# A change to a kernel

A Trainium2 kernel in Tile for eight cores. Each change is traced through the code before it is run; then its result is given, and at the end why.

## The inputs

From the reference program:

~~~python
kernel_name = 'mk_decoder_preln_d1_seqx_r2_f0b5b6'
~~~

The reference program's inputs, by name, type and shape, before any split over the cores:

~~~text
x: bfloat16 [2, 2048, 512]
ctx_1024: bfloat16 [2, 77, 512]
L0_attn_W_q: bfloat16 [512, 512]
L0_attn_W_k: bfloat16 [512, 512]
L0_attn_W_v: bfloat16 [512, 512]
L0_attn_W_o: bfloat16 [512, 512]
L0_ffn_weights: bfloat16 [512, 512]
L0_ffn_scale: bfloat16 [512]
L0_ffn_bias: bfloat16 [512]
~~~

## The kernel

This version passes the check below. Parts that the changes do not touch are left out, as marked.

~~~python
import ml_dtypes
import numpy as np
import concourse.bass as bass
from concourse import mybir
B, S, D, H, DK, FC = 2, 2048, 512, 16, 32, 77
# ... lines 6 to 14 stand in the diff
        "x": ("core_a", None, None),
        "ctx_1024": ("core_a", None, None),
        "L0_attn_W_q": heads,
        "L0_attn_W_k": heads,
        "L0_attn_W_v": heads,
    }
def _tables():
    inv = 1.0 / 10000.0 ** (np.arange(0, DK, 2, dtype=np.float32) / DK)
# ... lines 23 to 29 left out
class Clock:
    LAT = 0.2
# ... lines 32 to 34 left out
    def op(self, eng, cost, ready=0.0):
        start = max(self.t[eng], ready + self.LAT)
        self.t[eng] = start + cost
        return self.t[eng]
    def pe(self, cols, mode, ready=0.0):
        start = max(self.t["pe"] + (0.11 if mode != self.mode else 0.0), ready + self.LAT)
        self.mode = mode
        self.t["pe"] = start + cols / 1950.0
        return self.t["pe"]
def kernel(tc, ins, outs):
    nc = tc.nc
    bf, f32, f16 = mybir.dt.bfloat16, mybir.dt.float32, mybir.dt.float16
# ... lines 47 to 50 left out
    ck = Clock()
# ... lines 52 to 59 left out
    tok0 = nc.sync.snap((pid_sp % 4) * 128)
    tok0s = nc.sync.snap((pid_sp % 4) * 64)
    with (
        tc.manual_schedule(engines={ET.PE, ET.Activation, ET.DVE, ET.Pool, ET.SP}),
        tc.sbuf_pool(name="const", bufs=1) as cp,
        tc.sbuf_pool(name="xin", bufs=2) as xp,
# ... lines 66 to 76 stand in the diff
        cmat = cp.tile([128, 256], bf, name="cmat")
        ident, pswap = cmat[:, 0:128], cmat[:, 128:256]
        wraw = {nm: cp.tile([128, 512], bf, name=f"w{nm}") for nm in ("q", "k", "v")}
        A_.preload_act_table_set("natural_log_exp_and_others")
        def load_w(nm):
            nc.sync.dma_start(out=wraw[nm][:], in_=ins[f"L0_attn_W_{nm}"][:, :])
        for n in range(4):
            nc.sync.dma_start(out=xg[0][:, n, :], in_=x[0, n * 128 : (n + 1) * 128, :])
            if n == 0:
                nc.sync.dma_start(out=cmat[:], in_=cst_d[:, :])
        load_w("q")
        load_w("k")
        nc.sync.dma_start(out=rope[0][:], in_=rope_d[0])
        load_w("v")
        for grp in range(1, 4):
            nc.sync.dma_start(
                out=xg[grp][:],
                in_=x[0, grp * 512 : (grp + 1) * 512, :].rearrange("(n p) d -> p n d", p=128),
            )
            nc.sync.dma_start(out=rope[grp][:], in_=rope_d[grp])
        wo_raw = cp.tile([128, 4, 512], bf, name="wo_raw")
        nc.sync.dma_start(out=wo_raw[:], in_=ins["L0_attn_W_o"][:, :].rearrange("(n p) d -> p n d", p=128))
        wf_raw = cp.tile([128, 4, 512], bf, name="wf_raw")
        nc.sync.dma_start(out=wf_raw[:], in_=ins["L0_ffn_weights"][:, :].rearrange("(n p) d -> p n d", p=128))
        ctx_sb = cp.tile([FC, 512], bf, name="ctx_sb")
        nc.sync.dma_start(out=ctx_sb[:], in_=ctx[0, :, :])
        fscale = cp.tile([128, 4], bf, name="fscale")
        with nc.allow_non_contiguous_dma("small per-row scale"):
            nc.sync.dma_start(out=fscale[:], in_=ins["L0_ffn_scale"][:].rearrange("(n p) -> p n", p=128))
# ... lines 106 to 112 stand in the diff
            nc.sync.dma_start(out=t[:], in_=x[0, bass.ds(off + grp * 512 + qo, n), :])
            xown.append(t)
        dummy = cp.tile([128, 512], bf, name="dummy")
        V_.memset(dummy[:], 0.5)
        epsc = cp.tile([128, 1], f32, name="epsc")
        V_.memset(epsc[:], EPS)
        ones = cp.tile([128, 32], bf, name="ones")
# ... lines 120 to 140 stand in the diff
        rs = [cp.tile([128, 4], f32, name=f"rs{grp}") for grp in range(4)]
        def stats(grp, lo, hi):
            st = wp.tile([128, 2, 6], f32, name="st")
            for n in range(lo, hi):
# ... lines 145 to 171 stand in the diff
                V_.tensor_scalar(t[:], xg[grp][:, n, :], mv[grp][:, n, 0:1], rs[grp][:, n : n + 1], ALU.subtract, ALU.mult)
            else:
                G_.tensor_scalar(t[:], xg[grp][:, n, :], rs[grp][:, n : n + 1], nb[grp][:, n : n + 1], ALU.mult, ALU.add)
            xh[grp, n] = t
        def neg_mean_rstd(grp, lo, hi):
            G_.tensor_tensor(out=nb[grp][:, lo:hi], in0=mv[grp][:, lo:hi, 0], in1=rs[grp][:, lo:hi], op=ALU.mult)
            G_.tensor_scalar(nb[grp][:, lo:hi], nb[grp][:, lo:hi], -1.0, 0.0, ALU.mult, ALU.add)
        def group_rstd(grp, lo, hi):
            ve = wp.tile([128, 4], f32, name="ve")
# ... lines 181 to 283 stand in the diff
            yield e, 512
            p2 = mps.tile([128, 512], f32, name="m")
            T_.matmul(p2[:], pswap, ps[:], start=True, stop=True)
# ... lines 287 to 365 stand in the diff
                yield 0.0, 512
                ps = mps.tile([128, 4, 128], bf, name="m")
                for m in range(4):
                    T_.transpose(ps[:, m, :], wo_raw[:, m, g * 128 : (g + 1) * 128], ident)
                ck.pe(512, "f")
                evac_t(woT[:, g, :], ps[:].rearrange("p a b -> p (a b)"), 512)
            late["woT"] = woT
        def wf_task():
            sg = bp.tile([128, 4, 512], bf, name="xg")
            sm = cp.tile([128, 4], f32, name="sgm")
            fs = cp.tile([128, 4], f32, name="fs32")
            V_.tensor_copy(fs[:], fscale[:])
            for n in range(4):
                V_.tensor_scalar(sg[:, n, :], wf_raw[:, n, :], 0.0, 2.0, ALU.is_ge, ALU.mult)
                ck.op("dve", 0.33)
                if n % 2:
                    yield ck.t["dve"], 0
            for n in range(4):
                V_.tensor_reduce(out=sm[:, n : n + 1], in_=sg[:, n, :], axis=mybir.AxisListType.X, op=ALU.add)
                ck.op("dve", 0.65)
                yield ck.t["dve"], 0
            V_.tensor_scalar(sm[:], sm[:], 1.0 / 512.0, None, ALU.mult)
            for n in range(4):
                V_.tensor_scalar(sg[:, n, :], sg[:, n, :], sm[:, n : n + 1], fs[:, n : n + 1], ALU.subtract, ALU.mult)
                e = ck.op("dve", 0.33)
                if n % 2:
                    yield ck.t["dve"], 0
            wfT = bp.tile([128, 4, 512], bf, name="xg")
            for dt in range(4):
                yield e, 512
                ps = mps.tile([128, 4, 128], bf, name="m")
                for n in range(4):
                    T_.transpose(ps[:, n, :], sg[:, n, dt * 128 : (dt + 1) * 128], ident)
                ck.pe(512, "f")
                evac_t(wfT[:, dt, :], ps[:].rearrange("p a b -> p (a b)"), 512)
            late["wfT"] = wfT
        def ctx_task():
            cm = cp.tile([FC, 1], f32, name="cm")
            cc = w1.tile([FC, 512], bf, name="cc")
            V_.tensor_reduce(out=cm[:], in_=ctx_sb[:], axis=mybir.AxisListType.X, op=ALU.add)
            V_.tensor_scalar(cm[:], cm[:], 1.0 / 512.0, None, ALU.mult)
            V_.tensor_scalar(cc[:], ctx_sb[:], cm[:, 0:1], None, ALU.subtract)
            yield ck.op("dve", 1.2), 512
            cT = cp.tile([128, 4, FC], bf, name="cT")
            ps = mps.tile([128, 4, 128], bf, name="m")
            for dt in range(4):
                T_.transpose(ps[:, dt, 0:FC], cc[:, dt * 128 : (dt + 1) * 128], ident[0:FC, 0:FC])
# ... lines 413 to 418 stand in the diff
            m = wp.tile([128, 2], f32, name="lmv")
            V_.bn_aggr(m[:n], st[:n])
            e = ck.op("dve", 0.75)
            r = wp.tile([128, 1], f32, name="lrs")
            ve = wp.tile([128, 1], f32, name="lve")
            G_.tensor_scalar(ve[:n], m[:n, 1:2], 1.0, EPS, ALU.mult, ALU.add)
# ... lines 425 to 431 stand in the diff
            xt = wp.tile([128, 4, 128], bf, name="lxt")
            if final:
# ... lines 434 to 453 stand in the diff
            if final:
                A_.activation(x1[:n], wo[:n], AF.Copy)
                r, er = row_rstd(wo[:n], n)
# ... lines 457 to 483 stand in the diff
                e = ck.op("act", 0.15, e)
                V_.tensor_scalar(u[:n], u[:n], 1.0, None, ALU.add)
# ... lines 486 to 502 stand in the diff
            if final:
                A_.activation(x2[:n], op[:n], AF.Copy)
                r, er = row_rstd(op[:n], n)
# ... lines 506 to 530 stand in the diff
                cc.wait_inc(cc.sems[0], 16, acquire=[ev[:]])
# ... lines 532 to 582 stand in the diff
                if new:
                    active.append(a)
# ... lines 585 to 692 stand in the diff
~~~

## The check

Each version is built for the chip and then run in the instruction-level simulator with its race detector on. The run must end, and the outputs must be finite and agree with the reference within bounds. A version can fail by a data race, a semaphore race, a deadlock, NaN or inf, wrong values, a read of memory that it has not written, or a refusal by the build. The simulator fills memory that was never written with NaN and refuses most reads of bytes that still belong to an earlier tile. Tile gives a tile its slot at its first write; tiles of one tag take their slots in the order in which the code first writes them, while other ready work may be reordered; a deadlock over slots is found when the kernel is built.

## Change 1, to the kernel above

~~~diff
--- before.py
+++ after.py
@@ -6,9 +6,13 @@
 EPS = 1e-5
 GELU_A = 0.044715
 GELU_C = 1.5957691216057308
-NPT = 18
-CHUNKS = ((0, 0, 512), (1, 0, 512), (2, 0, 512), (3, 0, 256), (3, 256, 256))
-LAST = len(CHUNKS) - 1
+NPT = 14
+NQ = 256
+XCH = ((0, 0, 512), (1, 0, 512), (2, 0, 512), (3, 0, 256), (3, 256, 256))
+OWNER = {0: (0, 0), 1: (0, 256), 2: (1, 0), 3: (1, 256), 4: (2, 0), 5: (2, 256), 6: (3, 0), 7: (4, 0)}
+LAST = len(XCH) - 1
+BLOCKS = [(0, (0, 1)), (1, (0, 1)), (0, (2, 3)), (1, (2, 3)), (2, (0, 1, 2, 3)), (3, (0, 1, 2, 3))]
+BLOCKS += [(c, (4, 5)) for c in range(4)] + [(c, (6, 7)) for c in range(4)] + [(c, tuple(range(8))) for c in range(4, 8)]
 def input_shard_spec():
     heads = (("core_b", "hbm"), None)
     return {
@@ -66,11 +70,13 @@
         tc.sbuf_pool(name="work", bufs=2) as wp,
         tc.sbuf_pool(name="once", bufs=1) as w1,
         tc.sbuf_pool(name="big", bufs=4) as bp,
+        tc.sbuf_pool(name="od", bufs=2) as odp,
         tc.sbuf_pool(name="pt", bufs=NPT) as pp,
-        tc.psum_pool(name="sps", bufs=2) as sps,
         tc.psum_pool(name="ops", bufs=1) as ops,
-        tc.psum_pool(name="mps", bufs=2) as mps,
+        tc.psum_pool(name="mps", bufs=1) as mps,
     ):
+        sps_pool = tc.psum_pool(name="sps", bufs=2)
+        sps = sps_pool.__enter__()
         V_, A_, G_, T_ = nc.vector, nc.scalar, nc.gpsimd, nc.tensor
         xg = [bp.tile([128, 4, 512], bf, name="xg") for grp in range(4)]
         rope = [cp.tile([128, 2, 512], f16, name=f"rope{grp}") for grp in range(4)]
@@ -106,7 +112,7 @@
         biasb = cp.tile([128, 512], bf, name="biasb")
         nc.sync.dma_start(out=biasb[:], in_=ins["L0_ffn_bias"][:].unsqueeze(0).to_broadcast([128, 512]))
         xown = []
-        for j, (grp, qo, nq) in enumerate(CHUNKS):
+        for j, (grp, qo, nq) in enumerate(XCH):
             n = nq // 4
             t = cp.tile([n, 512], bf, name=f"xown{j}")
             off = tok0 if n == 128 else tok0s
@@ -120,21 +126,14 @@
         V_.memset(ones[:], 1.0)
         neghalf = cp.tile([128, 4], f32, name="neghalf")
         G_.memset(neghalf[:], -0.5)
-        masks, zero1 = [], cp.tile([128, 1], f32, name="zero1")
-        G_.memset(zero1[:], 0.0)
-        for m in range(2):
-            t = cp.tile([128, 1], f32, name=f"mask{m}")
-            for r in range(4):
-                G_.memset(t[32 * r : 32 * r + 32, :], 1.0 if r % 2 == m else 0.0)
-            masks.append(t)
-        wtile = ops.tile([128, 2, 512], f32, name="O")
+        wtile = ops.tile([128, 2, NQ], f32, name="O")
         def warm(n):
             for _ in range(n):
-                T_.matmul(wtile[:, 0, :], dummy[:, 0:128], dummy[:], start=True, stop=True)
+                T_.matmul(wtile[:].rearrange("p a b -> p (a b)"), dummy[:, 0:128], dummy[:], start=True, stop=True)
         warm(8)
         xT = [cp.tile([128, 4, 512], bf, name=f"xT{grp}") for grp in range(4)]
         KT = [cp.tile([128, 512], bf, name=f"K{g}") for g in range(4)]
-        QZ = [[cp.tile([128, 512], bf, name=f"Q{p}_{g}") for p in range(2)] for g in range(4)]
+        QT = [cp.tile([128, 512], bf, name=f"Q{g}") for g in range(4)]
         V = [cp.tile([128, 4, 128], bf, name=f"V{grp}") for grp in range(4)]
         mv = [cp.tile([128, 4, 2], f32, name=f"mv{grp}") for grp in range(4)]
         nb = [cp.tile([128, 4], f32, name=f"nb{grp}") for grp in range(4)]
@@ -145,27 +144,20 @@
                 V_.bn_stats(st[:, n - lo, :], xg[grp][:, n, :])
             for n in range(lo, hi):
                 V_.bn_aggr(mv[grp][:, n, :], st[:, n - lo, :])
-        def masked(eng, dst, src, m, sl=slice(0, 512)):
-            eng.tensor_scalar(dst[:, sl], src, masks[m][:, 0:1], zero1[:, 0:1], ALU.mult, ALU.add)
         wT = {}
         def wtrans(nm):
-            if nm == "v":
-                ps = mps.tile([128, 4, 128], bf, name="m")
-                for dt in range(4):
-                    T_.transpose(ps[:, dt, :], wraw[nm][:, dt * 128 : (dt + 1) * 128], ident)
-                t = cp.tile([128, 4, 128], bf, name="wTv")
-            else:
-                ps = sps.tile([128, 4, 256], f32, name="s")
-                for dt in range(4):
-                    T_.matmul(ps[:, dt, :], wraw[nm][:, dt * 128 : (dt + 1) * 128], cmat[:], start=True, stop=True)
-                t = cp.tile([128, 4, 256], bf, name=f"wT{nm}")
-            wT[nm] = t
-            return ps, t
+            ps = sps.tile([128, 3, 512], f32, name="s")
+            v = ps[:, 0:2, :].rearrange("p a b -> p (a b)").rearrange("p (d n) -> p d n", n=256)
+            for dt in range(4):
+                T_.matmul(v[:, dt, :], wraw[nm][:, dt * 128 : (dt + 1) * 128], cmat[:], start=True, stop=True)
+            wT[nm] = cp.tile([128, 4, 256], bf, name=f"wT{nm}")
+            return v, wT[nm]
         def ln_exp(grp, lo, hi):
             lv = wp.tile([128, 4], f32, name="lv")
             A_.activation(lv[:, lo:hi], mv[grp][:, lo:hi, 1], AF.Ln, bias=epsc[:, 0:1])
             A_.activation(rs[grp][:, lo:hi], lv[:, lo:hi], AF.Exp, scale=-0.5)
         xh = {}
+        st23 = cp.tile([128, 2, 6], f32, name="st23")
         def normalise_x(eng, grp, n):
             t = wp.tile([128, 512], bf, name=f"xh{n % 2}")
             if eng is V_:
@@ -181,103 +173,73 @@
             G_.tensor_scalar(ve[:, lo:hi], mv[grp][:, lo:hi, 1], 1.0, EPS, ALU.mult, ALU.add)
             G_.tensor_tensor(out=rs[grp][:, lo:hi], in0=ve[:, lo:hi], in1=neghalf[:, lo:hi], op=ALU.pow)
             neg_mean_rstd(grp, lo, hi)
-        def xtrans(grp, n):
-            ps = mps.tile([128, 4, 128], bf, name="m")
-            for dt in range(4):
-                T_.transpose(ps[:, dt, :], xh[grp, n][:, dt * 128 : (dt + 1) * 128], ident)
-            return ps
-        def evac_x(eng, ps, grp, n):
-            dst = xT[grp][:, :, n * 128 : (n + 1) * 128]
-            if eng is A_:
-                A_.activation(dst, ps[:], AF.Copy)
-            else:
-                V_.tensor_copy(dst, ps[:])
-        stats(0, 0, 2)
-        stats(0, 2, 4)
-        psq, tq = wtrans("q")
-        warm(2)
-        psk, tk = wtrans("k")
-        warm(3)
-        ln_exp(0, 0, 2)
-        ln_exp(0, 2, 4)
-        for n in range(3):
-            normalise_x(V_, 0, n)
-        neg_mean_rstd(0, 3, 4)
-        normalise_x(G_, 0, 3)
-        A_.activation(tq[:], psq[:], AF.Copy)
-        A_.activation(tk[:], psk[:], AF.Copy)
-        for n in range(2):
-            evac_x(V_, xtrans(0, n), 0, n)
-            warm(1)
-        for n in range(2, 4):
-            evac_x(A_, xtrans(0, n), 0, n)
-        asum = cp.tile([128, 2, 2], f32, name="asum")
-        junk = w1.tile([128, 512], f32, name="lr")
-        def act_stats(grp, n):
-            A_.activation(junk[:], xg[grp][:, n, :], AF.Copy, accum_out=asum[:, 0, n : n + 1])
-            A_.activation(junk[:], xg[grp][:, n, :], AF.Square, accum_out=asum[:, 1, n : n + 1])
-        def finish_act_stats(grp):
-            mean, var = mv[grp][:, 0:2, 0], mv[grp][:, 0:2, 1]
-            V_.tensor_scalar(mean, asum[:, 0, :], 1.0 / 512.0, None, ALU.mult)
-            msq = wp.tile([128, 2], f32, name="msq")
-            V_.tensor_tensor(out=msq[:], in0=mean, in1=mean, op=ALU.mult)
-            V_.scalar_tensor_tensor(out=var, in0=asum[:, 1, :], scalar=1.0 / 512.0, in1=msq[:], op0=ALU.mult, op1=ALU.subtract)
-        def rope_add(grp, t, dst, sl, o=0):
-            n = sl.stop - sl.start
+        def rope_add(grp, t, dst, sl):
             r = wp.tile([128, 2, 256], bf, name="tt")
-            V_.tensor_tensor(out=r[:, :, :n], in0=t[:, :, sl.start - o : sl.stop - o], in1=rope[grp][:, :, sl], op=ALU.mult)
-            V_.tensor_tensor(out=dst[:, sl], in0=r[:, 0, :n], in1=r[:, 1, :n], op=ALU.add)
-        def rot0(nm, t, sl, o=0):
+            V_.tensor_tensor(out=r[:], in0=t, in1=rope[grp][:, :, sl], op=ALU.mult)
+            V_.tensor_tensor(out=dst[:, sl], in0=r[:, 0, :], in1=r[:, 1, :], op=ALU.add)
+        def project(nm, t, grp, sl):
             for half in range(2):
                 for dt in range(4):
-                    T_.matmul(
-                        t[:, half, sl.start - o : sl.stop - o], wT[nm][:, dt, half * 128 : half * 128 + 128], xT[0][:, dt, sl],
-                        start=dt == 0, stop=dt == 3,
-                    )
-        def mask_q(sl):
-            masked(G_, QZ[0][1], qf[:, sl], 1, sl)
-            A_.activation(QZ[0][0][:, sl], qf[:, sl], AF.Copy, scale=masks[0][:, 0:1])
+                    T_.matmul(t[:, half, :], wT[nm][:, dt, half * 128 : half * 128 + 128], xT[grp][:, dt, sl], start=dt == 0, stop=dt == 3)
+        def bank(t, i):
+            return t[:, i, :].rearrange("p (a b) -> p a b", a=2)
         ha, hb = slice(0, 256), slice(256, 512)
-        k0, k1, k2 = slice(0, 128), slice(128, 384), slice(384, 512)
-        qa = sps.tile([128, 2, 512], f32, name="s")
-        qb = sps.tile([128, 2, 512], f32, name="s")
-        qf = wp.tile([128, 512], bf, name="qkf")
-        rot0("q", qa, ha)
-        stats(1, 2, 3)
-        rope_add(0, qa, qf, ha)
-        psv, tv = wtrans("v")
-        act_stats(1, 0)
-        mask_q(ha)
-        act_stats(1, 1)
-        rot0("q", qb, hb)
-        pk0 = mps.tile([128, 2, 128], f32, name="m")
-        rot0("k", pk0, k0)
-        V_.tensor_copy(tv[:], psv[:])
-        rope_add(0, qb, qf, hb)
-        mask_q(hb)
-        rope_add(0, pk0, KT[0], k0)
-        pk1 = mps.tile([128, 2, 256], f32, name="m")
-        rot0("k", pk1, k1, 128)
-        finish_act_stats(1)
-        ln_exp(1, 0, 2)
-        stats(1, 3, 4)
-        rope_add(0, pk1, KT[0], k1, 128)
-        group_rstd(1, 2, 4)
-        ck.t.update(pe=0.0, act=0.0, dve=1.8, pool=1.8)
-        k_ready = [0.0, 1.5] + [1e9] * 6
-        q_ready = [0.0, 1e9, 1e9, 1e9]
+        stats(0, 0, 2)
+        ln_exp(0, 0, 2)
+        psq, tq = wtrans("q")
+        warm(1)
+        psk, tk = wtrans("k")
+        V_.bn_stats(st23[:, 0, :], xg[0][:, 2, :])
+        normalise_x(V_, 0, 0)
+        normalise_x(V_, 0, 1)
+        A_.activation(tq[:], psq, AF.Copy)
+        A_.activation(tk[:], psk, AF.Copy)
+        x01 = mps.tile([128, 2, 4, 128], bf, name="m")
+        warm(1)
+        for n in range(2):
+            for dt in range(4):
+                T_.transpose(x01[:, n, dt, :], xh[0, n][:, dt * 128 : (dt + 1) * 128], ident)
+        warm(2)
+        V_.bn_stats(st23[:, 1, :], xg[0][:, 3, :])
+        for n in range(2):
+            V_.tensor_copy(xT[0][:, :, n * 128 : (n + 1) * 128], x01[:, n, :, :])
+        for n in range(2):
+            V_.bn_aggr(mv[0][:, 2 + n, :], st23[:, n, :])
+        group_rstd(0, 2, 4)
+        t2 = sps.tile([128, 3, 512], f32, name="s")
+        t3 = sps.tile([128, 3, 512], f32, name="s")
+        project("q", bank(t2, 0), 0, ha)
+        normalise_x(V_, 0, 2)
+        normalise_x(V_, 0, 3)
+        rope_add(0, bank(t2, 0), QT[0], ha)
+        project("k", bank(t3, 0), 0, ha)
+        for n in range(2):
+            tx = (t2, t3)[n][:, 2, :].rearrange("p (a b) -> p a b", a=4)
+            for dt in range(4):
+                T_.matmul(tx[:, dt, :], xh[0, 2 + n][:, dt * 128 : (dt + 1) * 128], ident, start=True, stop=True)
+            A_.activation(xT[0][:, :, (2 + n) * 128 : (3 + n) * 128], tx, AF.Copy)
+        rope_add(0, bank(t3, 0), KT[0], ha)
+        stats(1, 0, 2)
+        group_rstd(1, 0, 2)
+        ck.t.update(pe=0.0, act=0.0, dve=1.5, pool=1.5)
+        k_ready = [0.0] + [1e9] * 7
+        q_ready = [0.0] + [1e9] * 7
         v_ready = [1e9] * 8
-        s_ready = [0.0, 0.0, 0.0, 1.8] + [1e9] * 4
-        def rotary(nm, grp):
+        s_ready = [0.0, 0.0, 2.5] + [1e9] * 5
+        psum = {"free": 0.0}
+        def evac(cost, e):
+            psum["free"] = ck.op("dve", cost, e)
+            return psum["free"]
+        def rotary_q(grp):
             p1 = mps.tile([128, 512], f32, name="m")
             for dt in range(4):
                 if dt == 2:
-                    yield 0.0, 1024
-                T_.matmul(p1[:], wT[nm][:, dt, 0:128], xT[grp][:, dt, :], start=dt == 0, stop=dt == 3)
+                    yield 0.0, 1024, "hold"
+                T_.matmul(p1[:], wT["q"][:, dt, 0:128], xT[grp][:, dt, :], start=dt == 0, stop=dt == 3)
                 e = ck.pe(512, "f")
             ps = wp.tile([128, 512], bf, name="p1s")
             V_.tensor_copy(ps[:], p1[:])
-            e = ck.op("dve", 0.65, e)
+            e = evac(0.65, e)
             t1 = wp.tile([128, 512], bf, name="t1")
             V_.tensor_tensor(out=t1[:], in0=ps[:], in1=rope[grp][:, 0, :], op=ALU.mult)
             ck.op("dve", 0.4)
@@ -287,79 +249,95 @@
             e = ck.pe(512, "f", e)
             t2 = wp.tile([128, 512], bf, name="t2")
             V_.tensor_tensor(out=t2[:], in0=p2[:], in1=rope[grp][:, 1, :], op=ALU.mult)
-            e = ck.op("dve", 0.65, e)
-            full = wp.tile([128, 512], bf, name="qkf")
-            V_.tensor_tensor(out=full[:], in0=t1[:], in1=t2[:], op=ALU.add)
+            e = evac(0.65, e)
+            V_.tensor_tensor(out=QT[grp][:], in0=t1[:], in1=t2[:], op=ALU.add)
             e = ck.op("dve", 0.45)
-            for m in range(2):
-                masked(G_, QZ[grp][m], full[:], m)
-                e = ck.op("pool", 0.75, e)
-            q_ready[grp] = e
+            q_ready[2 * grp] = q_ready[2 * grp + 1] = e
         def v_half(hg):
             grp, o = hg // 2, 2 * (hg % 2)
             yield 0.0, 512
             ps = mps.tile([128, 2, 128], f32, name="m")
             for n in range(2):
                 if n:
-                    yield 0.0, 512
+                    yield 0.0, 512, "hold"
                 for dt in range(4):
                     T_.matmul(ps[:, n, :], xT[grp][:, dt, (o + n) * 128 : (o + n + 1) * 128], wT["v"][:, dt, :], start=dt == 0, stop=dt == 3)
                 e = ck.pe(512, "f")
             V_.tensor_copy(V[grp][:, o : o + 2, :], ps[:])
-            v_ready[hg] = ck.op("dve", 0.4, e)
-        def first_chunk_task():
-            pk2 = mps.tile([128, 2, 128], f32, name="m")
-            rot0("k", pk2, k2, 384)
-            rope_add(0, pk2, KT[0], k2, 384)
+            v_ready[hg] = evac(0.4, e)
+        def prefix_task():
+            yield 0.3, 2048, "hold"
+            project("k", bank(t3, 1), 0, hb)
+            e = ck.pe(2048, "f")
+            rope_add(0, bank(t3, 1), KT[0], hb)
+            k_ready[1] = ck.op("dve", 0.95, e)
+            yield 0.3, 2048, "hold"
+            project("q", bank(t2, 1), 0, hb)
+            e = ck.pe(2048, "f")
+            rope_add(0, bank(t2, 1), QT[0], hb)
+            q_ready[1] = ck.op("dve", 0.95, e)
+            yield 0.0, 512
+            ps = mps.tile([128, 4, 128], bf, name="m")
+            for dt in range(4):
+                T_.transpose(ps[:, dt, :], wraw["v"][:, dt * 128 : (dt + 1) * 128], ident)
+            wT["v"] = cp.tile([128, 4, 128], bf, name="wTv")
+            V_.tensor_copy(wT["v"][:], ps[:])
+            e = evac(0.4, ck.pe(512, "f"))
+            stats(1, 2, 4)
+            group_rstd(1, 2, 4)
+            s_ready[3] = ck.op("pool", 1.3, ck.op("dve", 1.4))
+            yield e, 0
             yield from v_half(0)
+            yield from v_half(1)
+        def group_task():
             for hg in range(2, 8):
                 grp, o = hg // 2, 2 * (hg % 2)
                 sl = slice(o * 128, o * 128 + 256)
                 while s_ready[hg] > 1e8:
                     yield ck.t["pe"] + 0.1, 0
                 for n in range(o, o + 2):
-                    if hg == 2 or hg < 5 and n == o:
+                    if hg < 4 or hg == 4 and n == o:
                         normalise_x(V_, grp, n)
                         e = ck.op("dve", 0.35, s_ready[hg])
                     else:
                         normalise_x(G_, grp, n)
                         e = ck.op("pool", 0.75, s_ready[hg])
-                if hg == 2:
-                    yield from v_half(1)
-                if hg == 4:
-                    yield 0.0, 1024
-                    yield from rotary("q", 1)
                 yield e, 512
                 ps = mps.tile([128, 4, 256], bf, name="m")
                 for n in range(2):
+                    if n:
+                        yield e, 512, "hold"
                     for dt in range(4):
                         T_.transpose(ps[:, dt, n * 128 : (n + 1) * 128], xh[grp, o + n][:, dt * 128 : (dt + 1) * 128], ident)
-                e = ck.pe(1024, "f", e)
+                    e2 = ck.pe(512, "f", e)
                 V_.tensor_copy(xT[grp][:, :, sl], ps[:])
-                e = ck.op("dve", 0.65, e)
+                e = evac(0.65, e2)
                 if hg + 2 < 8:
-                    g2 = grp + 1
-                    stats(g2, o, o + 2)
-                    group_rstd(g2, o, o + 2)
-                    s_ready[hg + 2] = ck.op("pool", 1.2, ck.op("dve", 1.4))
+                    stats(grp + 1, o, o + 2)
+                    group_rstd(grp + 1, o, o + 2)
+                    s_ready[hg + 2] = ck.op("pool", 1.3, ck.op("dve", 1.4))
                 yield e, 1024
                 pk = mps.tile([128, 2, 256], f32, name="m")
                 for half in range(2):
                     if half:
-                        yield 0.0, 1024
+                        yield 0.0, 1024, "hold"
                     for dt in range(4):
                         T_.matmul(pk[:, half, :], wT["k"][:, dt, half * 128 : half * 128 + 128], xT[grp][:, dt, sl], start=dt == 0, stop=dt == 3)
                     e = ck.pe(1024, "f", e)
-                rope_add(grp, pk, KT[grp], sl, sl.start)
-                k_ready[hg] = ck.op("dve", 0.95, e)
+                rope_add(grp, pk[:], KT[grp], sl)
+                evac(0.65, e)
+                k_ready[hg] = ck.op("dve", 0.3)
                 yield from v_half(hg)
+                if hg == 3:
+                    yield 0.0, 1024
+                    yield from rotary_q(1)
         def q_task(grp):
             yield 0.0, 1024
-            yield from rotary("q", grp)
+            yield from rotary_q(grp)
         late = {}
         def evac_t(dst, src, cols):
             V_.tensor_copy(dst, src)
-            return ck.op("dve", 0.065 + cols * 0.52 / 1000)
+            return evac(0.065 + cols * 0.52 / 1000, ck.t["pe"])
         def wo_task():
             woT = bp.tile([128, 4, 512], bf, name="xg")
             for g in range(4):
@@ -413,6 +391,9 @@
             ck.pe(512, "f")
             evac_t(cT[:], ps[:, :, 0:FC], 4 * FC)
             late["cT"] = cT
+        fin = {}
+        def tmp(shape, dt, final, name):
+            return (fin["pool"] if final else mps).tile(shape, dt, name=name if final else "m")
         def row_rstd(src, n):
             st = wp.tile([128, 6], f32, name="lst")
             V_.bn_stats(st[:n], src)
@@ -425,7 +406,7 @@
             G_.tensor_tensor(out=r[:n], in0=ve[:n], in1=neghalf[:n, 0:1], op=ALU.pow)
             return r, ck.op("pool", 0.9, e)
         def transposed(src, n, final):
-            ps = mps.tile([128, 4, 128], bf, name="m")
+            ps = tmp([128, 4, 128], bf, final, "fxt")
             for dt in range(4):
                 T_.transpose(ps[:, dt, :n], src[:n, dt * 128 : (dt + 1) * 128], ident[:n, :n])
             e = ck.pe(512, "f")
@@ -434,20 +415,20 @@
                 A_.activation(xt[:, :, :n], ps[:, :, :n], AF.Copy)
             else:
                 V_.tensor_copy(xt[:, :, :n], ps[:, :, :n])
-                e = ck.op("dve", 0.4, e)
+                e = evac(0.4, e)
             return xt, e
         def tail(j, rcv, ready, final):
-            grp, qo, nq = CHUNKS[j]
+            grp, qo, nq = XCH[j]
             n = nq // 4
             if not final:
                 yield ready, 1024
-            wo = mps.tile([128, 512], f32, name="m")
+            wo = tmp([128, 512], f32, final, "fwo")
             if final:
                 T_.matmul(wo[:n], ident[:n, :n], xown[j][:], start=True, stop=False)
                 warm_tail(10)
             for g in range(4):
                 if g == 2 and not final:
-                    yield 0.0, 1024
+                    yield 0.0, 1024, "hold"
                 T_.matmul(wo[:n], rcv[:, bass.ds(slot0 + g, 1), :], late["woT"][:, g, :], start=g == 0 and not final, stop=g == 3)
                 e = ck.pe(512, "f", ready)
             x1 = wp.tile([128, 512], bf, name="x1")
@@ -457,27 +438,30 @@
                 warm_tail(2)
             else:
                 V_.tensor_tensor(out=x1[:n], in0=wo[:n], in1=xown[j][:], op=ALU.add)
-                e = ck.op("dve", 0.65, e)
+                e = evac(0.65, e)
                 r, er = row_rstd(x1[:n], n)
             yield e, 512
             xt, e = transposed(x1, n, final)
             if final:
                 warm_tail(1)
             yield e, 400
-            hp = mps.tile([128, FC], f32, name="m")
+            hp = tmp([128, FC], f32, final, "fsm")
             for dt in range(4):
                 T_.matmul(hp[:n], xt[:, dt, :n], late["cT"][:, dt, :], start=dt == 0, stop=dt == 3)
             e = ck.pe(400, "f", e)
             g = wp.tile([128, FC], bf, name="g")
-            if final:
+            if final or fin.get("gelu"):
                 A_.activation(g[:n], hp[:n], AF.Gelu_apprx_tanh, scale=r[:n, 0:1])
+                e = max(e, er) + 0.5
+                psum["free"] = e
             else:
                 h = wp.tile([128, FC], f32, name="h")
                 V_.tensor_scalar(h[:n], hp[:n], r[:n, 0:1], None, ALU.mult)
+                evac(0.15, max(e, er))
                 u = wp.tile([128, FC], f32, name="u")
                 V_.tensor_tensor(out=u[:n], in0=h[:n], in1=h[:n], op=ALU.mult)
                 V_.scalar_tensor_tensor(out=u[:n], in0=u[:n], scalar=1.0 / GELU_A, in1=h[:n], op0=ALU.add, op1=ALU.mult)
-                e = ck.op("dve", 0.7, max(e, er))
+                e = ck.op("dve", 0.5)
                 while ck.t["act"] < e and not state.get("drain"):
                     yield e, 0
                 A_.activation(u[:n], u[:n], AF.Exp, scale=-GELU_C * GELU_A)
@@ -486,17 +470,19 @@
                 V_.reciprocal(u[:n], u[:n])
                 V_.tensor_tensor(out=g[:n], in0=u[:n], in1=h[:n], op=ALU.mult)
                 e = ck.op("dve", 1.0, e)
-            op = mps.tile([128, 512], f32, name="m")
             if final:
+                op = tmp([128, 512], f32, final, "fop")
                 T_.matmul(op[:n], ident[:n, :n], x1[:n], start=True, stop=False)
                 warm_tail(3)
             yield e, 128
-            gp = mps.tile([128, 128], bf, name="m")
+            gp = tmp([128, 128], bf, final, "fsm")
             T_.transpose(gp[:FC, :n], g[:n], ident[:n, :n])
             gT = wp.tile([128, 128], bf, name="gT")
             V_.tensor_copy(gT[:FC, :n], gp[:FC, :n])
-            e = ck.op("dve", 0.15, ck.pe(128, "f", e))
+            e = evac(0.15, ck.pe(128, "f", e))
             yield e, 512
+            if not final:
+                op = tmp([128, 512], f32, final, "fop")
             T_.matmul(op[:n], gT[:FC, :n], ctx_sb[:], start=not final, stop=True)
             e = ck.pe(512, "f", e)
             x2 = wp.tile([128, 512], bf, name="x2")
@@ -506,25 +492,26 @@
                 warm_tail(2)
             else:
                 V_.tensor_tensor(out=x2[:n], in0=op[:n], in1=x1[:n], op=ALU.add)
-                e = ck.op("dve", 0.65, e)
+                e = evac(0.65, e)
                 r, er = row_rstd(x2[:n], n)
             yield e, 512
             xt, e = transposed(x2, n, final)
             if final:
                 warm_tail(1)
             yield e, 1024
-            yp = mps.tile([128, 512], f32, name="m")
+            yp = tmp([128, 512], f32, final, "fyp")
             for dt in range(4):
                 if dt == 2:
-                    yield 0.0, 1024
+                    yield 0.0, 1024, "hold"
                 T_.matmul(yp[:n], xt[:, dt, :n], late["wfT"][:, dt, :], start=dt == 0, stop=dt == 3)
                 e = ck.pe(512, "f", e)
             y = wp.tile([128, 512], bf, name="y")
             V_.scalar_tensor_tensor(out=y[:n], in0=yp[:n], scalar=r[:n, 0:1], in1=biasb[:n], op0=ALU.mult, op1=ALU.add)
+            evac(0.65, max(e, er))
             V_.tensor_scalar(y[:n], y[:n], 100.0, -100.0, ALU.min, ALU.max)
             yo = xp.tile([n, 512], bf, name=f"yo{n}")
             V_.tensor_tensor(out=yo[:], in0=x2[:n], in1=y[:n], op=ALU.add)
-            ck.op("dve", 1.2, max(e, er))
+            ck.op("dve", 0.6)
             ev = (xp if n == 64 else w1).tile([n, 8, 512], bf, name=f"ev{n}")
             with tc.collective(replica_groups=group, shared_outs=[ev[:]], sems=1) as cc:
                 cc.remote_dma_broadcast_einops(ev[:], yo[:], remote_sem=cc.sems[0], repeat="R p f -> S p R f")
@@ -532,51 +519,46 @@
             t0 = grp * 512 + qo
             for b in range(2):
                 nc.sync.dma_start(out=out[b, t0 : t0 + nq, :].rearrange("(r p) f -> p r f", p=n), in_=ev[:, 4 * b : 4 * b + 4, :])
-        wt = {}
         def warm_tail(k):
-            if not wt:
-                wt[0] = sps.tile([128, 2, 512], f32, name="s")
+            if "warm" not in fin:
+                fin["warm"] = fin["pool"].tile([128, 512], f32, name="fwarm")
             for _ in range(k):
-                T_.matmul(wt[0][:, 0, :], dummy[:, 0:128], dummy[:], start=True, stop=True)
-        def normalise(j, o, e, final):
-            nq = CHUNKS[j][2]
+                T_.matmul(fin["warm"][:], dummy[:, 0:128], dummy[:], start=True, stop=True)
+        def normalise(X, o, e):
+            nq = XCH[X][2]
             n = nq // 4
             r = w1.tile([128, 512], f32, name="rcp")
             snd = xp.tile([128, 8, n], bf, name=f"snd{n}")
-            half = snd[:, 0:4, :].rearrange("p a b -> p (a b)")
-            if not final:
-                od = w1.tile([128, 2, 512], f32, name="od")
-                if j in saved:
-                    V_.tensor_tensor(out=od[:], in0=o[:], in1=saved[j][:], op=ALU.add)
-                else:
-                    V_.tensor_copy(od[:, :, :nq], o[:, :, :nq])
-                e = ck.op("dve", 1.13 * nq / 512, e)
-                o = od
-                V_.reciprocal(r[:, :nq], o[:, 1, :nq])
-                ck.op("dve", 3.3 * nq / 512)
+            if X < LAST:
+                for lo in range(0, nq, 256):
+                    V_.reciprocal(r[:, lo : lo + 256], o[:, 1, lo : lo + 256])
+                    e = ck.op("dve", 1.7, e)
             else:
                 lr = w1.tile([128, 512], f32, name="lr")
                 A_.activation(lr[:, :nq], o[:, 1, :nq], AF.Ln)
                 A_.activation(r[:, :nq], lr[:, :nq], AF.Exp, scale=-1.0)
-            V_.tensor_tensor(out=half, in0=o[:, 0, :nq], in1=r[:, :nq], op=ALU.mult)
+                A_.preload_act_table_set("gelu_apprx_tanh_and_others")
+                fin["gelu"] = True
+            V_.tensor_tensor(out=snd[:, 0:4, :].rearrange("p a b -> p (a b)"), in0=o[:, 0, :nq], in1=r[:, :nq], op=ALU.mult)
             V_.tensor_copy(snd[:, 4:8, :], snd[:, 0:4, :])
-            e2 = ck.op("dve", 0.95)
+            e = ck.op("dve", 0.95, e)
             rcv = xp.tile([128, 8, n], bf, name=f"rcv{n}")
             with tc.collective(replica_groups=group, shared_outs=[rcv[:]], sems=1) as cc:
                 cc.remote_dma_broadcast_einops(rcv[:], snd[:], remote_sem=cc.sems[0], rearrange="R p S f -> S p R f")
                 cc.wait_inc(cc.sems[0], 16, acquire=[rcv[:]])
-            if final:
-                A_.preload_act_table_set("gelu_apprx_tanh_and_others")
-            return rcv, e2 + 2.5, e
-        tasks = [first_chunk_task(), wo_task(), q_task(2), wf_task(), ctx_task(), q_task(3)]
+            return rcv, e + 2.5
+        tasks = [prefix_task(), group_task(), q_task(2), wo_task(), ctx_task(), wf_task(), q_task(3)]
         Ptile, exp_end = {}, {}
         avq = []
         state = {"O": None, "o_free": 0.0, "width": 1}
+        od, begun = {}, set()
+        left = {X: sum(len(k) for c, k in BLOCKS if OWNER[c][0] == X) for X in range(len(XCH))}
         active = []
         def heads():
-            while len(active) < state['width'] and tasks:
+            while len(active) < state["width"] and tasks:
                 advance([tasks.pop(0), None], new=True)
-            return active
+            held = [a for a in active if len(a[1]) > 2]
+            return held or active
         def advance(a, new=False):
             try:
                 a[1] = next(a[0])
@@ -585,108 +567,127 @@
             except StopIteration:
                 if not new:
                     active.remove(a)
-        def av_ready(j, kt):
-            e = max(exp_end[j, kt], v_ready[kt // 2])
-            return max(e, state["o_free"]) if kt in (0, 8) else e
-        saved = {}
+        def ready_at(a):
+            w = a[1]
+            return w[0] if len(w) > 2 or w[1] == 0 else max(w[0], psum["free"])
+        def av_ready(c, kp, first, last):
+            e = max(exp_end[c, kp], v_ready[kp])
+            return max(e, state["o_free"]) if first else e
         def emit_av():
-            j, kt = avq.pop(0)
-            e = av_ready(j, kt)
-            first = kt == 0 or j < 2 and kt == 8
-            last = kt == 15 or j < 2 and kt == 7
+            c, kp, first, last = avq.pop(0)
+            e = av_ready(c, kp, first, last)
+            X, off = OWNER[c]
             if first:
-                state["O"] = ops.tile([128, 2, 512], f32, name="O")
+                state["O"] = ops.tile([128, 2, NQ], f32, name="O")
             O = state["O"]
-            kg, kn = kt // 4, kt % 4
+            kg = kp // 2
             for which in range(2):
-                for h in range(4):
-                    lhsT = V[kg][:, kn, 32 * h : 32 * h + 32] if which == 0 else ones[:]
-                    nq = CHUNKS[j][2]
-                    T_.matmul(
-                        O[32 * h : 32 * h + 32, which, :nq], lhsT, Ptile[j, kt, h],
-                        start=first, stop=last, tile_position=(0, 32 * h), skip_group_check=True,
-                    )
-                e2 = ck.pe(nq, "c", e)
-            if last and kt == 7:
-                saved[j] = cp.tile([128, 2, 512], f32, name=f"half{j}")
-                V_.tensor_copy(saved[j][:], O[:])
-                state["o_free"] = ck.op("dve", 1.13, e2)
-            elif last:
-                rcv, ready, state["o_free"] = normalise(j, O, e2, j == LAST)
-                tasks.append(tail(j, rcv, ready, j == LAST))
+                for f in range(2):
+                    kn = 2 * (kp % 2) + f
+                    for h in range(4):
+                        lhsT = V[kg][:, kn, 32 * h : 32 * h + 32] if which == 0 else ones[:]
+                        T_.matmul(
+                            O[32 * h : 32 * h + 32, which, :], lhsT, Ptile[c, kp, h][:, f, :],
+                            start=first and f == 0, stop=last and f == 1, tile_position=(0, 32 * h), skip_group_check=True,
+                        )
+                    e2 = ck.pe(NQ, "c", e)
+            if not last:
+                left[X] -= 1
+                return
+            left[X] -= 1
+            if X == LAST:
+                rcv, ready = normalise(X, O, e2)
+                tasks.append(tail(X, rcv, ready, True))
+                return
+            if X not in od:
+                od[X] = odp.tile([128, 2, 512], f32, name="od")
+            dst = od[X][:, :, off : off + NQ]
+            if c in begun:
+                V_.tensor_tensor(out=dst, in0=O[:], in1=dst, op=ALU.add)
+            else:
+                V_.tensor_copy(dst, O[:])
+            begun.add(c)
+            state["o_free"] = ck.op("dve", 0.65, e2)
+            if left[X] == 0:
+                rcv, ready = normalise(X, od[X], state["o_free"])
+                tasks.append(tail(X, rcv, ready, False))
         def fill(limit):
             while True:
                 now = ck.t["pe"]
                 if now >= limit:
                     return
                 hs = heads()
-                fit = [a for a in hs if a[1][0] + ck.LAT <= now + 0.05 and now + a[1][1] / 1950.0 + 0.1 <= limit + 0.35]
-                if fit:
+                fit = [a for a in hs if ready_at(a) + ck.LAT <= now + 0.05 and now + a[1][1] / 1950.0 + 0.1 <= limit + SLACK]
+                av_ok = avq and av_ready(*avq[0]) + ck.LAT <= now + 0.05 and now + 0.64 <= limit + SLACK
+                if av_ok and len(avq) > AVMAX:
+                    emit_av()
+                elif fit:
                     advance(fit[0])
-                    continue
-                if avq and av_ready(*avq[0]) + ck.LAT <= now + 0.05 and now + 0.64 <= limit + 0.35:
+                elif av_ok:
                     emit_av()
-                    continue
-                nxt = [v for v in [a[1][0] for a in hs] + ([av_ready(*avq[0])] if avq else []) if now < v + ck.LAT < limit]
-                if not nxt:
-                    return
-                ck.t["pe"] = min(nxt) + ck.LAT
+                else:
+                    nxt = [ready_at(a) for a in hs] + ([av_ready(*avq[0])] if avq else [])
+                    nxt = [v for v in nxt if now < v + ck.LAT < limit]
+                    if not nxt:
+                        return
+                    ck.t["pe"] = min(nxt) + ck.LAT
+        SLACK, AVMAX = 0.6, 5
         hist = []
-        order = []
-        for j0, lo, hi in ((0, 0, 8), (1, 0, 8), (0, 8, 16), (1, 8, 16)):
-            order += [(j0, kt) for kt in range(lo, hi)]
-        for j0 in range(2, len(CHUNKS)):
-            order += [(j0, kt) for kt in range(16)]
-        for step, (j, kt) in enumerate(order):
-            state["width"] = 2 if step >= 24 else 1
-            kg, kn = kt // 4, kt % 4
-            grp, qo, nq = CHUNKS[j]
-            units = [[0], [1]] if nq == 512 else [[0, 1]]
-            for u in units:
-                while True:
-                    need = max(k_ready[kt // 2], q_ready[grp])
-                    now = ck.t["pe"]
-                    if need <= now + 0.3:
-                        break
-                    hs = heads()
-                    if hs and hs[0][1][0] <= now + 0.05:
-                        advance(hs[0])
-                    elif avq and av_ready(*avq[0]) <= now and now + 0.65 <= need:
-                        emit_av()
-                    else:
-                        ck.t["pe"] = min([need] + [max(a[1][0], now + 0.01) for a in hs[:1]])
-                s = sps.tile([128, 2, len(u), nq], f32, name="s")
-                for k, p in enumerate(u):
-                    for i in range(2):
-                        r = 64 * i
-                        T_.matmul(
-                            s[:, i, k, :], KT[kg][r : r + 64, kn * 128 : (kn + 1) * 128], QZ[grp][p][r : r + 64, qo : qo + nq],
-                            start=True, stop=True, tile_position=(r, 0),
-                        )
-                e = ck.pe(512, "r", hist[-2] if len(hist) > 1 else 0.0)
-                pt = pp.tile([128, 2, len(u), nq], bf, name="pt")
-                A_.activation(pt[:], s[:], AF.Exp, scale=DK ** -0.5)
-                e = ck.op("act", 0.904, e)
-                hist.append(e)
-                exp_end[j, kt] = e
-                for k, p in enumerate(u):
-                    for i in range(2):
-                        Ptile[j, kt, 2 * i + p] = pt[:, i, k, :]
-                if u is units[-1]:
-                    avq.append((j, kt))
-                while len(avq) > (NPT // 2 - 2 if nq == 512 else NPT - 4):
+        units = []
+        for c, kps in BLOCKS:
+            for kp in kps:
+                for h in range(4):
+                    units.append((c, kp, h, kp == kps[0], kp == kps[-1]))
+        for u0 in range(0, len(units), 3):
+            state["width"] = 2 if u0 >= 100 else 1
+            batch = units[u0 : u0 + 3]
+            while True:
+                need = max(max(k_ready[kp], q_ready[c]) for c, kp, _, _, _ in batch)
+                now = ck.t["pe"]
+                if need <= now + 0.3:
+                    break
+                hs = heads()
+                if hs and ready_at(hs[0]) <= now + 0.05:
+                    advance(hs[0])
+                elif avq and av_ready(*avq[0]) <= now and now + 0.65 <= need:
                     emit_av()
-                if step == len(order) - 1 and u is units[-1]:
-                    break
-                fill(hist[-2] + ck.LAT if len(hist) > 1 else ck.t["pe"])
+                else:
+                    ck.t["pe"] = min([need] + [max(ready_at(a), now + 0.01) for a in hs[:1]])
+            nb_ = len(batch)
+            s = sps.tile([128, 3, 512], f32, name="s")
+            sv = s[:].rearrange("p b (f n) -> p b f n", f=2)
+            for f in range(2):
+                for i, (c, kp, h, _, _) in enumerate(batch):
+                    kn, qo = 2 * (kp % 2) + f, NQ * (c % 2)
+                    T_.matmul(
+                        sv[:, i, f, :], KT[kp // 2][32 * h : 32 * h + 32, kn * 128 : (kn + 1) * 128], QT[c // 2][32 * h : 32 * h + 32, qo : qo + NQ],
+                        start=True, stop=True, tile_position=(32 * h, 0),
+                    )
+            e = ck.pe(2 * NQ, "r", hist[-2] if len(hist) > 1 else 0.0)
+            pt = pp.tile([128, 3, 2, NQ], bf, name="pt")
+            A_.activation(pt[:, :nb_], sv[:, :nb_], AF.Exp, scale=DK ** -0.5)
+            e = ck.op("act", 0.051 + 0.4267 * nb_, e)
+            hist.append(e)
+            for i, (c, kp, h, first, last) in enumerate(batch):
+                Ptile[c, kp, h] = pt[:, i]
+                if h == 3:
+                    exp_end[c, kp] = e
+                    avq.append((c, kp, first, last))
+            while len(avq) > (NPT * 3) // 4 - 3:
+                emit_av()
+            if u0 + 3 >= len(units):
+                break
+            fill(hist[-2] + ck.LAT if len(hist) > 1 else ck.t["pe"])
         state["drain"] = True
-        while len(avq) > 1:
-            fit = [a for a in heads() if a[1][0] <= ck.t["pe"]]
+        sps_pool.__exit__(None, None, None)
+        fin_pool = tc.psum_pool(name="fps", bufs=1)
+        fin["pool"] = fin_pool.__enter__()
+        while avq:
+            fit = [a for a in heads() if len(a[1]) > 2 or ready_at(a) <= ck.t["pe"]]
             if fit and av_ready(*avq[0]) > ck.t["pe"]:
                 advance(fit[0])
             else:
                 emit_av()
-        while avq:
-            emit_av()
         while heads():
-            advance(min(heads(), key=lambda a: a[1][0]))
+            advance(min(heads(), key=ready_at))
+        fin_pool.__exit__(None, None, None)
~~~

### Trace

1. Hunks in diff order.
 - Constants: `NPT` 18 to 14, `NQ = 256`; `CHUNKS` becomes `XCH`; `OWNER` and `BLOCKS` are added.
 - Pools: `od` is added (two slots), `mps` drops to one slot, and `sps` is entered by hand, innermost.
 - Masks are removed, `wtile` becomes [128,2,256], and `QT` replaces `QZ`.
 - `wtrans` uses [128,3,512] tiles of tag "s".
 - The prologue is rewritten around `x01`, `t2`, `t3`, `st23`.
 - `prefix_task`, `group_task` and `rotary_q` are new, with a third yield field "hold".
 - `tail` takes its PSUM through `tmp`; `warm_tail` uses `fin["pool"]`.
 - `normalise` and `emit_av` are redone with `od`, `begun`, `left`.
 - The main loop works on batches of three units, and `sps` is exited before `fps` is opened.

2. PSUM space. An "s" tile is 3*512*4 = 6144 bytes, three banks; two slots make six. `O` is 2*256*4 = 2048 bytes, one bank. `mps` is one slot: `x01` is 2*4*128*2 = 2048 bytes and `pk` is 2*256*4 = 2048, one bank each. The total is 8 banks, exactly the chip's count. After `sps_pool.__exit__` the `fps` tags fxt, fwo, fsm, fop, fyp, fwarm take six banks. The space closes.

3. Removed names. `masked`, `masks`, `zero1`, `QZ`, `saved`, `wt`, `act_stats` lose their writers. Every printed reader of them is removed or replaced. `wT["v"]` is now written in `prefix_task`, before its `yield from v_half(0)`, which is the first reader.

4. Row tiles in the scores. `tile_position=(32 * h, 0)` makes four row tiles, and the Trainium skill's PSUM page says that different row tiles may not write one bank at the same time. Unit i writes `sv[:, i, f, :]`: 2*256 fp32 fill exactly bank i of the tile. One unit has one h, so both f writes in a bank come from the same row tile. Batch 0 puts h = 0, 1, 2 on banks 0, 1, 2. That arrangement is clean.

5. Single-slot `mps`. Could two tasks each hold the slot across a yield? The yields inside an accumulating tile carry "hold", and `return held or active` then offers only the holder. A new task started by `heads()` reaches its first yield without touching `mps`: `prefix_task`, `q_task`, `wo_task` and a non-final `tail` yield first, `group_task` only normalises, and `wf_task` and `ctx_task` do DVE work. In a non-final `tail`, `op` is allocated after `gT` is copied. No conflict here.

6. Slots of tag "s" by hand, two slots. Allocation 1 is `psq`'s tile and 2 is `psk`'s; both are read by the `A_.activation(tq...)` and `(tk...)` copies and then finished. Allocation 3 is `t2`, first written by `project("q", bank(t2, 0), 0, ha)`; allocation 4 is `t3`, first written by `project("k", bank(t3, 0), 0, ha)`. Both slots now belong to `t2` and `t3`.

7. When are `t2` and `t3` last used? In `prefix_task`: `project("k", bank(t3, 1), 0, hb)` with its rope_add, then `project("q", bank(t2, 1), 0, hb)` with its rope_add. These are later writes and reads of the same two tiles, so neither slot can be released before them.

8. Is `prefix_task` emitted before the loop's first "s" tile? The clocks are set with `pe=0.0`, `k_ready = [0.0] + ...`, `q_ready = [0.0] + ...`. Batch 0 is (0,0,h=0), (0,0,1), (0,0,2). `need` = 0, `now` = 0, so `if need <= now + 0.3: break` leaves before `heads()` is called. Then `s = sps.tile([128, 3, 512], f32, name="s")` is allocation 5, written at once by the score matmuls of batch 0. No instruction of `prefix_task` exists yet: a generator runs only when advanced, and `heads()` is its sole starter.

9. After batch 0, `hist` has one entry, so `fill(ck.t["pe"])` returns at `now >= limit`. Batch 1 is (0,0,3), (0,1,0), (0,1,1); `k_ready[1]` is 1e9, so the wait loop calls `heads()`, and only then are the two `project` calls emitted. They stand on the PE queue behind batch 0's score matmuls.

10. The cycle. Batch 0's first score matmul needs a slot of "s". One frees only after the projection into `t3` bank 1 or `t2` bank 1, and its DVE reader. Both projections are PE work written after that score matmul. `tc.manual_schedule(engines={ET.PE, ...})` puts PE under written order, so the projections cannot pass the stuck matmul. The score waits for the slot, the slot for the projection, the projection for the score. The tile has no third slot: all eight banks are taken (step 2). Could other ready work be moved ahead? Only if PE order were left free, which the `manual_schedule` line names PE to exclude.

11. Remaining place: AV accumulation. `O` holds numerator and denominator in one bank, and `start=first and f == 0` is given for both `which` values. For block (0,(0,1)): at kp 0, which 0 starts, f = 1 adds; then which 1 starts and, by the skill's PSUM page, clears the written bits of the whole 2 KiB bank in that quadrant, numerator columns included. At kp 1, which 0, f = 0 has no start and finds clear bits, so it overwrites. The numerator loses kp 0's share while the denominator keeps everything. The same happens at the first kp of every block. In the older code each half had its own bank. This gives finite wrong values if the run gets that far.

12. V before use: a forced `emit_av` needs more than 14*3//4-3 = 7 queue entries. Keys of kp 2 need `group_task`, which runs after `prefix_task` has emitted `v_half(0)` and `v_half(1)`, so kp 0 and 1 are written first. `pt`: seven queued entries are 28 units plus up to three, inside 14*3 = 42. `od`: X = 0 and 1 hold two slots; X = 2 begins with chunk 4, after both are normalised. These hold.

13. The final tail: the last `avq` entry stays queued until the drain (a forced pop needs more than seven entries), so `fin["pool"]` exists when `tail(X, rcv, ready, True)` starts.

14. Weighing. Two faults stand: the slot cycle of steps 6 to 10, which the build would meet first, and the cleared written bits of step 11, which would give wrong values at run time should the scheduler move the projections ahead. The forecast is a deadlock over the "s" slots, with wrong values as the runner-up.

Verdict before the run: it deadlocks (chance of passing: 8 in 100).

### Result

The version deadlocked.

~~~text
concourse.bass_interp.DeadlockException: Deadlock detected!
Tile s_322 (needed by I-323, InstMatmult from kernel.py::662) is waiting for a slot of tag 's' (without tag= or offset=, a tile's tag is its name) of pool 'sps' (bufs=2); all of that tag's slots are held by s_274, s_275.
If the tiles on a line above must be live at the same time, raise bufs= for their tag or give some of them another tag.
Core 0, ins I-324, InstMatmult from kernel.py::662 deadlocked waiting for instruction I-323, InstMatmult from kernel.py::662 to start in instruction I-324
Core 0, ins I-325, InstMatmult from kernel.py::662 deadlocked waiting for instruction I-324, InstMatmult from kernel.py::662 to start in instruction I-325
Core 0, ins I-327, InstMatmult from kernel.py::662 deadlocked waiting for instruction I-325, InstMatmult from kernels/tile_own_b
~~~

## Trying a fix

Steps 6 to 10 found it: `s_274` and `s_275` are `t2` and `t3`, and `s_322`, needed by I-323, is batch 0's score tile. `prefix_task` must project into `mps`, whose slot is free. Step 11's second start in `O` needs mending too.

~~~diff
--- before.py
+++ after.py
@@ -268,13 +268,15 @@
         def prefix_task():
             yield 0.3, 2048, "hold"
-            project("k", bank(t3, 1), 0, hb)
+            pk = mps.tile([128, 2, 256], f32, name="m")
+            project("k", pk, 0, hb)
             e = ck.pe(2048, "f")
-            rope_add(0, bank(t3, 1), KT[0], hb)
-            k_ready[1] = ck.op("dve", 0.95, e)
+            rope_add(0, pk[:], KT[0], hb)
+            k_ready[1] = evac(0.95, e)
             yield 0.3, 2048, "hold"
-            project("q", bank(t2, 1), 0, hb)
+            pq = mps.tile([128, 2, 256], f32, name="m")
+            project("q", pq, 0, hb)
             e = ck.pe(2048, "f")
-            rope_add(0, bank(t2, 1), QT[0], hb)
-            q_ready[1] = ck.op("dve", 0.95, e)
+            rope_add(0, pq[:], QT[0], hb)
+            q_ready[1] = evac(0.95, e)
             yield 0.0, 512
             ps = mps.tile([128, 4, 128], bf, name="m")
@@ -589,5 +591,5 @@
                         T_.matmul(
                             O[32 * h : 32 * h + 32, which, :], lhsT, Ptile[c, kp, h][:, f, :],
-                            start=first and f == 0, stop=last and f == 1, tile_position=(0, 32 * h), skip_group_check=True,
+                            start=first and f == 0 and which == 0, stop=last and f == 1, tile_position=(0, 32 * h), skip_group_check=True,
                         )
                     e2 = ck.pe(NQ, "c", e)
~~~

The last readers of `t2` and `t3` now precede batch 0 in the code, so both "s" slots come free. Each new `mps` tile fills one bank and is read before the next yield; the total stays eight banks. In `O`, the single start clears each quadrant's bits and the first denominator matmul overwrites. The main risk is a later fault that the deadlock hid, in the tails or the `fps` pool. Chance of passing: 77 in 100.

The patched version passed the check.

The run confirms that both mends together pass; neither hunk ran alone, so the need for the `start=` one rests on the PSUM rule, and the patched version was not run on a chip. The patch cures both faults. It gives up the two ready-made banks: the q projection now waits for the k `rope_add` to read the single `mps` slot. The "must" before the patch is too strong: emitting both projections in the prologue, before batch 0, would also put the last uses of `t2` and `t3` ahead of the first score tile, but that was not run.

## Why change 1 failed

The rule that decides the deadlock is in the message: a new tile of a tag waits while other tiles hold all of that tag's slots, and an engine kept in written order cannot reach the later work that would free one. Before the change, the work moved into `first_chunk_task` took its PSUM from `mps`, so no generator still had to use an `s` tile when the score loop began; the one in `warm_tail` was first written only by the final tail.

The second rule is that of the Trainium skill's PSUM page: a start clears the written bits of the whole bank in each quadrant it writes, so two sums open there at once can share only the first start. Before the change, 512 fp32 columns gave each half of `O` a bank of its own.

On a chip. The build stops while the instructions are being ordered, so no program exists and nothing reaches a chip.

The trace in hindsight. Steps 7 to 10 decided the deadlock. Step 12 is false in "28 units plus up to three": when a new batch writes its `pt`, seven entries (28), three units of an unfinished entry and three new ones make up to 34, still inside 42. Step 10's "puts PE under written order" was a reading of the `manual_schedule` line; the message bears it out.

Step 11's second fault was never run with the deadlock gone, so no message shows it. The patched version does not have it: `and which == 0` leaves one clearing start per quadrant in each block, since each `h` writes a quadrant of its own. Step 3 covers printed readers only.

To carry over. When work that still uses a pool's tiles moves into a generator, find which statement first advances it, and check that no tile of the same tag needing one of those slots is written earlier on an engine kept in written order. When two sums open at once come to share a bank, on disjoint columns, give only the first matmul issued there in each quadrant the start, or keep the sums in separate banks.
